# A change to a kernel

A Trainium2 kernel in Tile. Each change is traced through the code before it is run; then its result is given, and at the end why.

## The inputs

From the reference program:

~~~python
kernel_name = 'mk_sandwich_d2_jaxref_r8_893c63'
~~~

The reference program's inputs, by name, type and shape:

~~~text
L0_attn_x: float32 [4, 512, 256]
L0_attn_A_log: float32 [256, 16]
L0_attn_D: float32 [256]
L0_attn_W_xproj: float32 [96, 256]
L0_attn_W_dt: float32 [256, 64]
L0_attn_b_dt: float32 [256]
L0_ffn_gamma: float32 [256]
L0_ffn_beta: float32 [256]
L0_ffn_weight: float32 [256, 256]
L0_ffn_bias: float32 [256]
L0_ffn_alpha: float32 [256]
L1_attn_W_delta: float32 [256, 128]
L1_attn_W_dt: float32 [128, 256]
L1_attn_b_dt: float32 [256]
L1_attn_W_B: float32 [256, 16]
L1_attn_W_C: float32 [256, 16]
L1_attn_A_log: float32 [256, 16]
L1_attn_D: float32 [256]
L1_ffn_gate_w: float32 [16, 256]
L1_ffn_w1: float32 [16, 176, 256]
L1_ffn_w2: float32 [16, 256, 176]
L1_ffn_w3: float32 [16, 176, 256]
L1_ffn_sw1: float32 [352, 256]
L1_ffn_sw2: float32 [256, 352]
L1_ffn_sw3: float32 [352, 256]
~~~

## The kernel

This version passes the check below.

~~~python
from contextlib import ExitStack
import numpy as np
import concourse.bacc as bacc
import concourse.bass as bass
import concourse.tile as tile
from concourse import mybir
from concourse._compat import with_exitstack
from concourse.bass_utils import run_bass_kernel_spmd
from concourse.masks import make_identity
F32 = mybir.dt.float32
BF16 = mybir.dt.bfloat16
I32 = mybir.dt.int32
U32 = mybir.dt.uint32
AF = mybir.ActivationFunctionType
ALU = mybir.AluOpType
AX = mybir.AxisListType
PSUM = bass.MemoryType.PSUM
DRAM = bass.MemoryType.DRAM
P = 128
NB = 4
L = 512
D = 256
NS = 16
TB = L // P
T = NB * L
NE = 16
NI = 176
CI = 88
SI = 352
EPS = 1e-5
ACT_SET_EXP_LN = 6
GROUPS = ((0, 1), (2, 3))
BB_ENG = ("act", "dve", "act", "dve")
P_DVE = (5, 11)
H_BUFS = 3
BB_BUFS = 2
ORDER = ((0, 0), (0, 1), (0, 2), (1, 0), (1, 1), (0, 3), (1, 2), (1, 3))
MID = 1
DIRECT = (((2, 5, 8, 11, 14),) * NB, ((2, 5, 8, 11, 14),) * NB)
P_BUFS = 2
@with_exitstack
def tile_block(
    ctx: ExitStack,
    tc: tile.TileContext,
    x,
    a_A_log,
    a_D,
    a_W_xproj,
    a_W_dt,
    a_b_dt,
    f_gamma,
    f_beta,
    f_weight,
    f_bias,
    f_alpha,
    c_W_delta,
    c_W_dt,
    c_b_dt,
    c_W_B,
    c_W_C,
    c_A_log,
    c_D,
    m_gate,
    m_w1,
    m_w2,
    m_w3,
    m_sw1,
    m_sw2,
    m_sw3,
    out,
):
    nc = tc.nc
    nc.scalar.add_instruction(
        mybir.InstLoadActFuncSet(
            name=nc.get_next_instruction_name(),
            engine=mybir.EngineType.Activation,
            act_func_set_id=ACT_SET_EXP_LN,
        )
    )
    xf = x.flatten_outer_dims()
    of = out.flatten_outer_dims()
    const = ctx.enter_context(tc.tile_pool(name="const", bufs=1))
    work = ctx.enter_context(tc.tile_pool(name="work", bufs=2))
    small = ctx.enter_context(tc.tile_pool(name="small", bufs=4))
    ps = ctx.enter_context(tc.tile_pool(name="ps", bufs=2, space=PSUM))
    psb = ctx.enter_context(tc.tile_pool(name="psb", bufs=2, space=PSUM))
    psy = ctx.enter_context(tc.tile_pool(name="psy", bufs=1, space=PSUM))
    dram = ctx.enter_context(tc.tile_pool(name="dram", bufs=1, space=DRAM))
    def pmo(name):
        return ps.tile([P, 512], F32, tag="mo", name=name)
    def pmm(name):
        return ps.tile([P, 512], F32, tag="mm", name=name)
    xres = const.tile([P, NB * TB, D], F32, tag="xres", name="xres")
    def load_x(b):
        nc.sync.dma_start(
            xres[:, b * TB : (b + 1) * TB, :],
            xf[b * L : (b + 1) * L, :].rearrange("(k p) d -> p k d", p=P),
        )
    load_x(0)
    ident = const.tile([P, P], F32, tag="ident", name="ident")
    make_identity(nc, ident)
    identb = const.tile([P, P], BF16, tag="identb", name="identb")
    nc.vector.tensor_copy(identb, ident)
    zer = const.tile([1, 512], BF16, tag="zer", name="zer")
    nc.gpsimd.memset(zer, 0.0)
    epst = const.tile([P, 1], F32, tag="epst", name="epst")
    nc.gpsimd.memset(epst, EPS)
    def load_cols(src, name, eng):
        t = const.tile([P, 2], F32, tag=name, name=name)
        eng.dma_start(t, src.rearrange("(h p) -> p h", p=P))
        return t
    def load_A(src, name, eng):
        t = const.tile([P, 2, NS], F32, tag=name, name=name)
        eng.dma_start(t, src.rearrange("(h p) n -> p h n", p=P))
        nc.scalar.activation(t, t, AF.Exp)
        nc.vector.tensor_scalar_mul(t, t, -1.0)
        return t
    def stage(shape, name, tag):
        if tag == "wexp":
            return work.tile(shape, F32, tag="xm", name=name, bufs=2)
        if tag == "wexp2":
            return work.tile(shape, F32, tag="w2n", name=name, bufs=1)
        return work.tile(shape, F32, tag="z", name=name, bufs=2)
    wx_n = stage([96, D], "wx_n", "wsmall")
    nc.sync.dma_start(wx_n, a_W_xproj)
    wdt_n = stage([P, 2, 64], "wdt_n", "wsmall")
    nc.sync.dma_start(wdt_n, a_W_dt.rearrange("(h p) r -> p h r", p=P))
    bdt0 = load_cols(a_b_dt, "bdt0", nc.sync)
    A0 = load_A(a_A_log, "A0", nc.sync)
    D0 = load_cols(a_D, "D0", nc.sync)
    wxT = const.tile([P, 2, 96], F32, tag="wxT", name="wxT")
    pt = pmm("pt_wx")
    for c in range(2):
        nc.tensor.transpose(
            pt[:, c * 96 : (c + 1) * 96], wx_n[:, c * P : (c + 1) * P], ident[:96, :96]
        )
    nc.vector.tensor_copy(wxT, pt[:, :192].rearrange("p (c e) -> p c e", c=2))
    wdtT0 = const.tile([64, D], F32, tag="wdtT0", name="wdtT0")
    pt = pmm("pt_wdt")
    for h in range(2):
        nc.tensor.transpose(pt[:64, h * P : (h + 1) * P], wdt_n[:, h, :], ident)
    nc.vector.tensor_copy(wdtT0, pt[:64, :D])
    wdel = const.tile([P, 2, P], F32, tag="wdel", name="wdel")
    wbc = const.tile([P, 2, 2 * NS], F32, tag="wbc", name="wbc")
    wdt1 = const.tile([P, D], F32, tag="wdt1", name="wdt1")
    load_x(1)
    load_x(2)
    load_x(3)
    def ln_stats(srcs, name):
        k = len(srcs)
        st = small.tile([P, TB, 6], F32, tag="st", name=f"st_{name}")
        mv = small.tile([P, TB, 2], F32, tag="mv", name=f"mv_{name}")
        for i, s in enumerate(srcs):
            nc.vector.bn_stats(st[:, i, :], s)
            nc.vector.bn_aggr(mv[:, i, :], st[:, i, :])
        return mv, rstd(mv[:, :k, 1], name, k)
    def rstd(var, name, k):
        r0 = small.tile([P, TB], F32, tag="r0", name=f"r0_{name}")
        nc.scalar.activation(r0[:, :k], var, AF.Ln, bias=epst)
        nc.scalar.activation(r0[:, :k], r0[:, :k], AF.Exp, scale=-0.5)
        t = small.tile([P, TB], F32, tag="nt", name=f"nt_{name}")
        rs = small.tile([P, TB], F32, tag="rs", name=f"rs_{name}")
        nc.vector.scalar_tensor_tensor(t[:, :k], var, EPS, r0[:, :k], ALU.add, ALU.mult)
        nc.vector.tensor_tensor(t[:, :k], t[:, :k], r0[:, :k], ALU.mult)
        nc.vector.tensor_scalar(t[:, :k], t[:, :k], -0.5, 1.5, ALU.mult, ALU.add)
        nc.vector.tensor_tensor(rs[:, :k], r0[:, :k], t[:, :k], ALU.mult)
        return rs
    def ln_apply(dst, src, mv, rs, i):
        nc.vector.tensor_scalar(
            dst, src, mv[:, i, 0:1], rs[:, i : i + 1], ALU.subtract, ALU.mult
        )
    def layernorm(src, name, tag="t4", bufs=3):
        mv, rs = ln_stats([src[:, i, :] for i in range(TB)], name)
        xn = work.tile([P, TB, D], F32, tag=tag, name=f"xn_{name}", bufs=bufs)
        for i in range(TB):
            ln_apply(xn[:, i, :], src[:, i, :], mv, rs, i)
        return xn
    def to_dmajor(xn, name, tag="xnT", copy_eng=("act", "dve")):
        xnT = work.tile([P, 2, L], F32, tag=tag, name=f"{tag}_{name}")
        for h in range(2):
            pt = pmm(f"pt_{name}_{h}")
            for i in range(TB):
                nc.tensor.transpose(
                    pt[:, i * P : (i + 1) * P], xn[:, i, h * P : (h + 1) * P], ident
                )
            if copy_eng[h] == "act":
                nc.scalar.copy(xnT[:, h, :], pt)
            else:
                nc.vector.tensor_copy(xnT[:, h, :], pt)
        return xnT
    def residual_ln(ysb, b, name):
        mv, rs = ln_stats([ysb[:, i, :] for i in range(TB)], name)
        for i in range(TB):
            ln_apply(ysb[:, i, :], ysb[:, i, :], mv, rs, i)
            xi = xres[:, b * TB + i, :]
            nc.vector.tensor_tensor(xi, xi, ysb[:, i, :], ALU.add)
    cdram = dram.tile([2, NB, 2 * NS, L], F32, tag="cdram", name="cdram")
    last_cb = [None]
    class Attn:
        pass
    def attn_prep(l, b):
        s = Attn()
        nm = f"{l}_{b}"
        xb = xres[:, b * TB : (b + 1) * TB, :]
        xn = layernorm(xb, f"a{nm}")
        xnT = to_dmajor(xn, f"a{nm}")
        pj = pmm(f"pj_{nm}")
        if l == 0:
            for c in range(2):
                nc.tensor.matmul(
                    pj[:96, :], wxT[:, c, :], xnT[:, c, :], start=(c == 0), stop=(c == 1)
                )
            pjs = work.tile([96, L], F32, tag="pjs", name=f"pjs_{nm}", bufs=1)
            nc.scalar.copy(pjs, pj[:96, :])
            r_in, wdt, kr = pjs[:64, :], wdtT0, 64
            bc0 = 64
            bcs = pjs
        else:
            for c in range(2):
                nc.tensor.matmul(
                    pj, wdel[:, c, :], xnT[:, c, :], start=(c == 0), stop=(c == 1)
                )
            rs_ = work.tile([P, L], F32, tag="rjs", name=f"rjs_{nm}", bufs=1)
            nc.scalar.copy(rs_, pj)
            pb = pmm(f"pb_{nm}")
            for c in range(2):
                nc.tensor.matmul(
                    pb[:32, :], wbc[:, c, :], xnT[:, c, :], start=(c == 0), stop=(c == 1)
                )
            bcs = work.tile([96, L], F32, tag="pjs", name=f"pjs_{nm}", bufs=1)
            nc.scalar.copy(bcs[:32, :], pb[:32, :])
            r_in, wdt, kr = rs_, wdt1, P
            bc0 = 0
        nc.sync.dma_start(cdram[l, b], bcs[bc0 : bc0 + 2 * NS, :])
        pB = pmm(f"pB_{nm}")
        for i in range(TB):
            nc.tensor.transpose(
                pB[:, i * 32 : (i + 1) * 32],
                bcs[bc0 : bc0 + 32, i * P : (i + 1) * P],
                ident[bc0 : bc0 + 32, bc0 : bc0 + 32],
            )
        s.Btok = work.tile([P, TB, 32], F32, tag="Btok", name=f"Btok_{nm}")
        nc.scalar.copy(s.Btok, pB[:, : TB * 32].rearrange("p (k e) -> p k e", k=TB))
        bdt = bdt0 if l == 0 else bdt1
        s.dtT = work.tile([P, 2, L], F32, tag="dtT", name=f"dtT_{nm}")
        uT = work.tile([P, 2, L], F32, tag="uT", name=f"uT_{nm}", bufs=2)
        s.uT = uT
        for h in range(2):
            pz = pmm(f"pz_{nm}_{h}")
            nc.tensor.matmul(
                pz, wdt[:kr, h * P : (h + 1) * P], r_in, start=True, stop=True
            )
            bh = bdt[:, h : h + 1]
            w = work.tile([P, L], F32, tag="spw", name=f"spw_{nm}_{h}", bufs=1)
            u = work.tile([P, L], F32, tag="spu", name=f"spu_{nm}_{h}", bufs=1)
            dth = s.dtT[:, h, :]
            nc.scalar.activation(w, pz, AF.Abs, bias=bh)
            nc.scalar.activation(w, w, AF.Exp, scale=-1.0)
            nc.scalar.activation(dth, pz, AF.Relu, bias=bh)
            nc.vector.tensor_scalar(u, w, 1.0, None, ALU.add)
            nc.vector.scalar_tensor_tensor(w, u, -1.0, w, ALU.add, ALU.subtract)
            nc.scalar.activation(u, u, AF.Ln)
            nc.vector.tensor_tensor(u, u, w, ALU.subtract)
            nc.vector.tensor_tensor(dth, dth, u, ALU.add)
            nc.vector.tensor_tensor(uT[:, h, :], dth, xnT[:, h, :], ALU.mult)
        s.u = work.tile([P, TB, D], F32, tag="u", name=f"u_{nm}")
        for k in range(2):
            pu = pmm(f"pu_{nm}_{k}")
            for i in range(2):
                for h in range(2):
                    tb = 2 * k + i
                    nc.tensor.transpose(
                        pu[:, i * D + h * P : i * D + (h + 1) * P],
                        uT[:, h, tb * P : (tb + 1) * P],
                        ident,
                    )
            nc.scalar.copy(
                s.u[:, 2 * k : 2 * k + 2, :], pu.rearrange("p (i d) -> p i d", i=2)
            )
        Dl = D0 if l == 0 else D1
        s.xD = xnT
        for h in range(2):
            nc.vector.tensor_scalar_mul(xnT[:, h, :], xnT[:, h, :], Dl[:, h : h + 1])
        s.A = A0 if l == 0 else A1
        return s
    def attn_scan(l, b, s, mid, mid2, fil):
        nm = f"{l}_{b}"
        py = psy.tile([P, TB, D], F32, tag="y", name=f"py_{nm}")
        pyf = py.rearrange("p k d -> p (k d)")
        for k in range(2):
            nc.tensor.matmul(
                pyf[:, k * 512 : (k + 1) * 512],
                zer[:, :P],
                zer,
                start=True,
                stop=False,
                skip_group_check=True,
            )
        def acc(src, h):
            for i in range(TB):
                nc.tensor.matmul(
                    py[:, i, h * P : (h + 1) * P],
                    src[:, i * P : (i + 1) * P],
                    ident,
                    start=False,
                    stop=False,
                    is_transpose=True,
                    skip_group_check=True,
                )
        for h in range(2):
            acc(s.xD[:, h, :], h)
        NCH = 2
        cb = None
        hh2 = [None, None]
        for n in range(NS):
            if n == MID:
                mid()
            if n == 8:
                mid2()
            fil(1)
            if n % NCH == 0:
                cb = work.tile([P, NCH, L], F32, tag="cb", name=f"cb_{nm}_{n}", bufs=3)
                last_cb[0] = nc.sync.dma_start(
                    cb, cdram[l, b, NS + n : NS + n + NCH, :].partition_broadcast(P)
                ).ins
            direct = n in DIRECT[l][b]
            if direct:
                bd = work.tile([P, 2, L], F32, tag="bd", name=f"bd_{nm}_{n}", bufs=2)
                bc = work.tile([P, L], F32, tag="bc", name=f"bc_{nm}_{n}", bufs=2)
                nc.sync.dma_start(bc, cdram[l, b, n, :].partition_broadcast(P))
                nc.gpsimd.tensor_tensor(
                    bd, s.uT, bc[:, None, :].to_broadcast([P, 2, L]), ALU.mult
                )
            else:
                bb = work.tile([P, TB, D], F32, tag="bb", name=f"bb_{nm}_{n}", bufs=BB_BUFS)
                for i in range(TB):
                    sc = s.Btok[:, i, n : n + 1]
                    if BB_ENG[i] == "act":
                        nc.scalar.activation(
                            bb[:, i, :], s.u[:, i, :], AF.Copy, scale=sc
                        )
                    else:
                        nc.vector.tensor_scalar_mul(bb[:, i, :], s.u[:, i, :], sc)
            for h in range(2):
                if n % 2 == 0:
                    hh2[h] = work.tile(
                        [P, 2, L], F32, tag="h", name=f"h_{nm}_{n}_{h}", bufs=H_BUFS
                    )
                pb = psb.tile([P, L], F32, tag="pb", name=f"pb_{nm}_{n}_{h}")
                if direct:
                    a, bx = pb, bd[:, h, :]
                else:
                    for i in range(TB):
                        nc.tensor.transpose(
                            pb[:, i * P : (i + 1) * P],
                            bb[:, i, h * P : (h + 1) * P],
                            ident,
                        )
                    a = work.tile([P, L], F32, tag="a", name=f"a_{nm}_{n}_{h}", bufs=3)
                    bx = pb
                nc.scalar.activation(
                    a, s.dtT[:, h, :], AF.Exp, scale=s.A[:, h, n : n + 1]
                )
                nc.vector.tensor_tensor_scan(
                    hh2[h][:, n % 2, :], a, bx, 0.0, ALU.mult, ALU.add
                )
            if n % 2 == 1:
                for h in range(2):
                    pr = work.tile(
                        [P, 2, L], F32, tag="p", name=f"p_{nm}_{n}_{h}", bufs=P_BUFS
                    )
                    eng = nc.vector if (n - 1 + h) in P_DVE else nc.gpsimd
                    eng.tensor_tensor(pr, hh2[h], cb, ALU.mult)
                    acc(pr[:, 0, :], h)
                    acc(pr[:, 1, :], h)
        ysb = work.tile([P, TB, D], F32, tag="t4", name=f"ysb_{nm}", bufs=3)
        for k in range(2):
            nc.scalar.copy(
                ysb[:, 2 * k : 2 * k + 2, :], py[:, 2 * k : 2 * k + 2, :]
            )
        return ysb
    def ffn0(b):
        nm = f"f{b}"
        xb = xres[:, b * TB : (b + 1) * TB, :]
        mv, rs = ln_stats([xb[:, i, :] for i in range(TB)], nm)
        v2 = small.tile([P, TB], F32, tag="v2", name=f"v2_{nm}")
        nc.vector.tensor_tensor(v2, rs, rs, ALU.mult)
        nc.vector.tensor_tensor(v2, v2, mv[:, :, 1], ALU.mult)
        rs2 = rstd(v2, nm + "i", TB)
        nc.vector.tensor_tensor(rs, rs, rs2, ALU.mult)
        xn = work.tile([P, TB, D], F32, tag="t4", name=f"xn_{nm}", bufs=3)
        for i in range(TB):
            ln_apply(xn[:, i, :], xb[:, i, :], mv, rs, i)
        sT = work.tile([P, 2, L], BF16, tag="sT", name=f"sT_{nm}", bufs=1)
        for h in range(2):
            pt = pmm(f"pt_{nm}_{h}")
            for i in range(TB):
                nc.tensor.transpose(
                    pt[:, i * P : (i + 1) * P], xn[:, i, h * P : (h + 1) * P], ident
                )
            nc.scalar.activation(
                sT[:, h, :], pt, AF.Sign, bias=fbet[:, h : h + 1], scale=fgam[:, h : h + 1]
            )
        ysb = work.tile([P, TB, D], F32, tag="t4", name=f"ysb_{nm}", bufs=3)
        for k in range(2):
            po = pmm(f"po_{nm}_{k}")
            for i in range(2):
                tb = 2 * k + i
                for c in range(2):
                    nc.tensor.matmul(
                        po[:, i * D : (i + 1) * D],
                        sT[:, c, tb * P : (tb + 1) * P],
                        swT[:, c, :],
                        start=(c == 0),
                        stop=(c == 1),
                    )
            yk = ysb[:, 2 * k : 2 * k + 2, :]
            nc.vector.tensor_tensor(
                yk,
                po.rearrange("p (i d) -> p i d", i=2),
                fbias[:, None, :].to_broadcast([P, 2, D]),
                ALU.add,
            )
            nc.vector.tensor_tensor(
                yk, yk, falph[:, None, :].to_broadcast([P, 2, D]), ALU.mult
            )
        residual_ln(ysb, b, nm + "o")
    def prep_ffn0():
        g = load_cols(f_gamma, "fgam", nc.sync)
        be = load_cols(f_beta, "fbet", nc.sync)
        bi = const.tile([P, D], F32, tag="fbias", name="fbias")
        nc.sync.dma_start(bi, f_bias.partition_broadcast(P))
        al = const.tile([P, D], F32, tag="falph", name="falph")
        nc.sync.dma_start(al, f_alpha.partition_broadcast(P))
        wn = stage([P, 2, D], "fw_n", "wsmall")
        nc.sync.dma_start(wn, f_weight.rearrange("(h p) i -> p h i", p=P))
        st = small.tile([P, 2, 6], F32, tag="fst", name="fst", bufs=1)
        mv = small.tile([P, 2, 2], F32, tag="fmv", name="fmv", bufs=1)
        sg = work.tile([P, 2, D], BF16, tag="sT", name="fsg", bufs=1)
        for h in range(2):
            nc.vector.bn_stats(st[:, h, :], wn[:, h, :])
            nc.vector.bn_aggr(mv[:, h, :], st[:, h, :])
            nc.vector.tensor_scalar(
                wn[:, h, :], wn[:, h, :], mv[:, h, 0:1], None, ALU.subtract
            )
            nc.scalar.activation(sg[:, h, :], wn[:, h, :], AF.Sign)
        w = const.tile([P, 2, D], BF16, tag="swT", name="swT")
        for c in range(2):
            pt = ps.tile([P, 1024], BF16, tag="mm", name=f"pt_fw{c}")
            for h in range(2):
                nc.tensor.transpose(
                    pt[:, h * P : (h + 1) * P], sg[:, h, c * P : (c + 1) * P], identb
                )
            nc.vector.tensor_copy(w[:, c, :], pt[:, :D])
        return g, be, bi, al, w
    def prep_attn1():
        b = load_cols(c_b_dt, "bdt1", nc.sync)
        A = load_A(c_A_log, "A1", nc.sync)
        d = load_cols(c_D, "D1", nc.sync)
        nc.sync.dma_start(wdel, c_W_delta.rearrange("(h p) r -> p h r", p=P))
        nc.sync.dma_start(wbc[:, :, :NS], c_W_B.rearrange("(h p) n -> p h n", p=P))
        nc.sync.dma_start(wbc[:, :, NS:], c_W_C.rearrange("(h p) n -> p h n", p=P))
        nc.sync.dma_start(wdt1, c_W_dt)
        return b, A, d
    s00 = attn_prep(0, 0)
    fgam, fbet, fbias, falph, swT = prep_ffn0()
    bdt1, A1, D1 = prep_attn1()
    gT = const.tile([P, 2, NE], F32, tag="gT", name="gT")
    w13d = dram.tile([NE, P, 2 * SI], F32, tag="w13d", name="w13d")
    w2d = dram.tile([NE, CI, 2 * D], F32, tag="w2d", name="w2d")
    s13 = const.tile([P, 2, 2, SI], F32, tag="s13", name="s13")
    s2T = const.tile([P, 3, D], F32, tag="s2T", name="s2T")
    SCH = ((0, 128), (128, 128), (256, 96))
    def prep_gate():
        g = stage([NE, D], "g_n", "wsmall")
        nc.sync.dma_start(g, m_gate)
        pt = pmm("pt_g")
        for c in range(2):
            nc.tensor.transpose(
                pt[:, c * NE : (c + 1) * NE], g[:, c * P : (c + 1) * P], ident[:NE, :NE]
            )
        nc.vector.tensor_copy(gT, pt[:, : 2 * NE].rearrange("p (c e) -> p c e", c=2))
    def prep_expert(e):
        wn = stage([CI, 4, D], f"wn{e}", "wexp")
        nc.sync.dma_start(wn[:, 0:2, :], m_w1[e].rearrange("(k p) d -> p k d", p=CI))
        nc.sync.dma_start(wn[:, 2:4, :], m_w3[e].rearrange("(k p) d -> p k d", p=CI))
        w2n = stage([P, 2, NI], f"w2n{e}", "wexp2")
        nc.sync.dma_start(w2n, m_w2[e].rearrange("(h p) i -> p h i", p=P))
        wt = work.tile([P, 2, SI], F32, tag="w13", name=f"w13s{e}", bufs=3)
        w2t = work.tile([CI, 2, D], F32, tag="w2", name=f"w2s{e}", bufs=3)
        for c in range(2):
            pt = pmo(f"pt_w{e}_{c}")
            for k in range(4):
                nc.tensor.transpose(
                    pt[:, k * CI : (k + 1) * CI],
                    wn[:, k, c * P : (c + 1) * P],
                    ident[:CI, :CI],
                )
            if c == 0:
                nc.scalar.copy(wt[:, c, :], pt[:, :SI])
            else:
                nc.vector.tensor_copy(wt[:, c, :], pt[:, :SI])
        pt = pmo(f"pt_w2{e}")
        for k in range(2):
            for h in range(2):
                nc.tensor.transpose(
                    pt[:CI, k * D + h * P : k * D + (h + 1) * P],
                    w2n[:, h, k * CI : (k + 1) * CI],
                    ident,
                )
        nc.scalar.copy(w2t, pt[:CI, :].rearrange("p (k d) -> p k d", k=2))
        nc.sync.dma_start(w13d[e], wt.rearrange("p c f -> p (c f)"))
        nc.sync.dma_start(w2d[e], w2t.rearrange("p c f -> p (c f)"))
    def prep_shared():
        for w, src in ((0, m_sw1), (1, m_sw3)):
            wn = stage([P, 3, D], f"sn{w}", "wexp")
            nc.sync.dma_start(
                wn[:, 0:2, :], src[0:256, :].rearrange("(k p) d -> p k d", p=P)
            )
            nc.sync.dma_start(wn[:96, 2, :], src[256:352, :])
            for c in range(2):
                pt = pmo(f"pt_s{w}_{c}")
                for k, (o, n) in enumerate(SCH):
                    nc.tensor.transpose(
                        pt[:, o : o + n], wn[:n, k, c * P : (c + 1) * P], ident[:n, :n]
                    )
                nc.vector.tensor_copy(s13[:, c, w, :], pt[:, :SI])
        wn = stage([P, 2, SI], "sn2", "wexp")
        nc.sync.dma_start(wn, m_sw2.rearrange("(h p) i -> p h i", p=P))
        for k, (o, n) in enumerate(SCH):
            pt = pmo(f"pt_s2_{k}")
            for h in range(2):
                nc.tensor.transpose(
                    pt[:n, h * P : (h + 1) * P], wn[:, h, o : o + n], ident
                )
            nc.vector.tensor_copy(s2T[:n, k, :], pt[:n, :D])
    iota16 = const.tile([P, NE], F32, tag="iota16", name="iota16")
    nc.gpsimd.iota(
        iota16,
        [[1, NE]],
        base=0,
        channel_multiplier=0,
        allow_small_or_imprecise_dtypes=True,
    )
    tri = const.tile([P, P], BF16, tag="tri", name="tri")
    ones = const.tile([P, P], BF16, tag="ones", name="ones")
    nc.gpsimd.memset(ones, 1.0)
    nc.gpsimd.affine_select(
        tri,
        ones,
        pattern=[[1, P]],
        compare_op=ALU.is_gt,
        fill=0.0,
        base=0,
        channel_multiplier=-1,
    )
    NTMAX = max(len(g) * L * 2 // P + NE - 1 for g in GROUPS)
    iota128 = const.tile([1, NTMAX], F32, tag="iota128", name="iota128")
    nc.gpsimd.iota(
        iota128,
        [[P, NTMAX]],
        base=0,
        channel_multiplier=0,
        allow_small_or_imprecise_dtypes=True,
    )
    onesf = const.tile([P, NE], F32, tag="onesf", name="onesf")
    nc.gpsimd.memset(onesf, 1.0)
    xs_d, ys_d = [], []
    zrow = const.tile([P, D], F32, tag="zrow", name="zrow")
    nc.gpsimd.memset(zrow, 0.0)
    for gi, g in enumerate(GROUPS):
        nt = len(g) * L * 2 // P + NE - 1
        xd = dram.tile([nt * P, D], F32, tag=f"xs{gi}", name=f"xs{gi}")
        yd = dram.tile([nt * P, D], F32, tag=f"ys{gi}", name=f"ys{gi}")
        xs_d.append(xd)
        ys_d.append(yd)
    zero_ins = {}
    def after(later, earlier):
        tc.add_manual_dep(
            later.ins,
            earlier.ins.name,
            mybir.DependencyInfo(mybir.DependencyClass.Sync, mybir.DependencyReason.DATA),
            reason="rows of the slot buffer",
        )
    def zero_slots(gi):
        nt = len(GROUPS[gi]) * L * 2 // P + NE - 1
        with tc.issue_after(last_cb[0]):
            zero_ins[gi] = nc.sync.dma_start(
                xs_d[gi].rearrange("(k p) d -> p k d", p=P),
                zrow[:, None, :].to_broadcast([P, nt, D]),
            )
    def moe_pre(b, st):
        nm = f"m{b}"
        xb = xres[:, b * TB : (b + 1) * TB, :]
        xn = layernorm(xb, nm, tag="xm", bufs=2)
        st.xn[b] = xn
        tT = to_dmajor(xn, nm, tag="xnT")
        pl = pmm(f"pl_{nm}")
        for i in range(TB):
            for c in range(2):
                nc.tensor.matmul(
                    pl[:, i * NE : (i + 1) * NE],
                    tT[:, c, i * P : (i + 1) * P],
                    gT[:, c, :],
                    start=(c == 0),
                    stop=(c == 1),
                )
        j0 = st.bs.index(b) * TB
        lg = st.lg[:, j0 : j0 + TB, :]
        nc.vector.tensor_copy(lg, pl[:, : TB * NE].rearrange("p (k e) -> p k e", k=TB))
        for i in range(TB):
            nc.vector.max(st.m8[:, j0 + i, :], lg[:, i, :])
            nc.vector.max_index(st.i8[:, j0 + i, :], st.m8[:, j0 + i, :], lg[:, i, :])
        return tT
    def shared(b, tT):
        nm = f"s{b}"
        hT = work.tile([P, 3, L], F32, tag="shT", name=f"shT_{nm}", bufs=1)
        for k, (o, n) in enumerate(SCH):
            p1 = pmo(f"p1_{nm}_{k}")
            p3 = pmo(f"p3_{nm}_{k}")
            for w, pp in ((0, p1), (1, p3)):
                for c in range(2):
                    nc.tensor.matmul(
                        pp[:n, :],
                        s13[:, c, w, o : o + n],
                        tT[:, c, :],
                        start=(c == 0),
                        stop=(c == 1),
                    )
            g = hT[:n, k, :]
            nc.scalar.activation(g, p1[:n, :], AF.Exp, scale=-1.0)
            nc.scalar.activation(g, g, AF.Ln, bias=1.0)
            nc.scalar.activation(g, g, AF.Exp, scale=-1.0)
            nc.vector.tensor_tensor(g, p1[:n, :], g, ALU.mult)
            nc.vector.tensor_tensor(g, p3[:n, :], g, ALU.mult)
        z = work.tile([P, TB, D], F32, tag="z", name=f"z_{nm}", bufs=2)
        for k2 in range(2):
            pz = pmo(f"pzz_{nm}_{k2}")
            for i in range(2):
                tb = 2 * k2 + i
                for k, (o, n) in enumerate(SCH):
                    nc.tensor.matmul(
                        pz[:, i * D : (i + 1) * D],
                        hT[:n, k, tb * P : (tb + 1) * P],
                        s2T[:n, k, :],
                        start=(k == 0),
                        stop=(k == 2),
                    )
            nc.scalar.copy(
                z[:, 2 * k2 : 2 * k2 + 2, :], pz.rearrange("p (i d) -> p i d", i=2)
            )
        return z
    class Moe:
        pass
    def moe_group(gi):
        st = Moe()
        st.bs = list(GROUPS[gi])
        st.nb = len(st.bs)
        st.xn = {}
        J = st.nb * TB
        st.J = J
        st.lg = work.tile([P, J, NE], F32, tag="lg", name=f"lg{gi}", bufs=1)
        st.m8 = work.tile([P, J, 8], F32, tag="m8", name=f"m8{gi}", bufs=1)
        st.i8 = work.tile([P, J, 8], U32, tag="i8", name=f"i8{gi}", bufs=1)
        st.z = {}
        st.scat = []
        return st
    def moe_route(gi, st):
        J = st.J
        nt = J * 2 + NE - 1
        mx = st.m8[:, :, 0:1]
        ex = work.tile([P, J, NE], F32, tag="ex", name=f"ex{gi}", bufs=1)
        nc.vector.tensor_tensor(ex, st.lg, mx.to_broadcast([P, J, NE]), ALU.subtract)
        nc.scalar.activation(ex, ex, AF.Exp)
        sm = work.tile([P, J], F32, tag="sm", name=f"sm{gi}", bufs=1)
        nc.vector.reduce_sum(sm, ex, axis=AX.X)
        nc.vector.reciprocal(sm, sm)
        st.w = work.tile([P, J, 2], F32, tag="wk", name=f"wk{gi}", bufs=2)
        nc.vector.tensor_tensor(
            st.w, st.m8[:, :, 0:2], mx.to_broadcast([P, J, 2]), ALU.subtract
        )
        nc.scalar.activation(st.w, st.w, AF.Exp)
        nc.vector.tensor_tensor(
            st.w, st.w, sm[:, :, None].to_broadcast([P, J, 2]), ALU.mult
        )
        fi = work.tile([P, J, 2], F32, tag="fi", name=f"fi{gi}", bufs=1)
        nc.vector.tensor_copy(fi, st.i8[:, :, 0:2])
        oh = work.tile([P, J, 2, NE], F32, tag="oh", name=f"oh{gi}", bufs=1)
        nc.vector.tensor_tensor(
            oh,
            iota16[:, None, None, :].to_broadcast([P, J, 2, NE]),
            fi[:, :, :, None].to_broadcast([P, J, 2, NE]),
            ALU.is_equal,
        )
        mk = work.tile([P, J, NE], BF16, tag="mk", name=f"mk{gi}", bufs=1)
        nc.vector.tensor_tensor(mk, oh[:, :, 0, :], oh[:, :, 1, :], ALU.add)
        cm = work.tile([P, J, NE], BF16, tag="cm", name=f"cm{gi}", bufs=1)
        nc.vector.tensor_copy(cm[:, 0, :], mk[:, 0, :])
        for j in range(1, J):
            nc.vector.tensor_tensor(cm[:, j, :], cm[:, j - 1, :], mk[:, j, :], ALU.add)
        pr = pmm(f"pr{gi}")
        for j in range(J):
            sl = pr[:, j * NE : (j + 1) * NE]
            nc.tensor.matmul(sl, tri, mk[:, j, :], start=True, stop=(j == 0))
            if j:
                nc.tensor.matmul(sl, ones, cm[:, j - 1, :], start=False, stop=True)
        pc = pmm(f"pc{gi}")
        nc.tensor.matmul(pc[:, :NE], ones, cm[:, J - 1, :], start=True, stop=True)
        ci = work.tile([P, NE], I32, tag="ci", name=f"ci{gi}", bufs=1)
        nc.vector.tensor_scalar(ci, pc[:, :NE], 127.0, None, ALU.add)
        nc.vector.tensor_scalar(
            ci, ci, 7, 7, ALU.arith_shift_right, ALU.logical_shift_left
        )
        pad = work.tile([P, NE], F32, tag="pad", name=f"pad{gi}", bufs=1)
        nc.vector.tensor_copy(pad, ci)
        bend = work.tile([P, NE], F32, tag="bend", name=f"bend{gi}", bufs=1)
        nc.vector.tensor_tensor_scan(bend, onesf, pad, 0.0, ALU.mult, ALU.add)
        nc.vector.tensor_tensor(pad, bend, pad, ALU.subtract)
        pos = work.tile([P, J, NE], F32, tag="ex", name=f"pos{gi}", bufs=1)
        nc.vector.tensor_tensor(
            pos,
            pr[:, : J * NE].rearrange("p (j e) -> p j e", j=J),
            pad[:, None, :].to_broadcast([P, J, NE]),
            ALU.add,
        )
        nc.vector.tensor_tensor(
            oh, oh, pos[:, :, None, :].to_broadcast([P, J, 2, NE]), ALU.mult
        )
        nc.vector.reduce_sum(fi, oh, axis=AX.X)
        st.slot = work.tile([P, J, 2], U32, tag="slot", name=f"slot{gi}", bufs=2)
        nc.vector.tensor_copy(st.slot, fi)
        cmp = work.tile([1, nt, NE], F32, tag="shT", name=f"cmp{gi}", bufs=1)
        nc.vector.tensor_tensor(
            cmp,
            bend[0:1, None, :].to_broadcast([1, nt, NE]),
            iota128[:, :nt, None].to_broadcast([1, nt, NE]),
            ALU.is_le,
        )
        te = work.tile([1, nt], F32, tag="te", name=f"te{gi}", bufs=1)
        nc.vector.reduce_sum(te, cmp, axis=AX.X)
        st.te = work.tile([1, nt], I32, tag="tei", name=f"tei{gi}", bufs=2)
        nc.vector.tensor_scalar(st.te, te, float(NE - 1), None, ALU.min)
        for j in range(J):
            b = st.bs[j // TB]
            for k in range(2):
                sc = nc.gpsimd.indirect_dma_start(
                    xs_d[gi],
                    bass.IndirectOffsetOnAxis(ap=st.slot[:, j, k : k + 1], axis=0),
                    st.xn[b][:, j % TB, :],
                    None,
                )
                tc.declare_no_dep(sc.ins, group=f"sc{gi}", reason="rows are distinct")
                tc.add_to_no_dep_group(f"sc{gi}", sc.ins)
                after(sc, zero_ins[gi])
                st.scat.append(sc)
    def moe_tile(gi, st, i, tail):
        nm = f"t{gi}_{i}"
        xe = work.tile([P, D], F32, tag="xe", name=f"xe_{nm}", bufs=2)
        ld = nc.sync.dma_start(xe, xs_d[gi][i * P : (i + 1) * P, :])
        for sc in st.scat:
            after(ld, sc)
        e = nc.sync.value_load(st.te[0:1, i : i + 1], min_val=0, max_val=NE - 1)
        wt = work.tile([P, 2, SI], F32, tag="w13", name=f"w13_{nm}", bufs=3)
        nc.sync.dma_start(
            wt.rearrange("p c f -> p (c f)"),
            w13d[bass.ds(e, 1)].rearrange("a p f -> (a p) f"),
        )
        w2t = work.tile([CI, 2, D], F32, tag="w2", name=f"w2_{nm}", bufs=3)
        nc.sync.dma_start(
            w2t.rearrange("p c f -> p (c f)"),
            w2d[bass.ds(e, 1)].rearrange("a p f -> (a p) f"),
        )
        if tail and i % 4 == 2:
            pa = pmm(f"pa_{nm}")
            pc = pmm(f"pc_{nm}")
        elif tail and i % 4 == 1:
            pa = psb.tile([P, L], F32, tag="pb", name=f"pa_{nm}")
            pc = psb.tile([P, L], F32, tag="pb", name=f"pc_{nm}")
        elif tail and i % 4 == 3:
            py = psy.tile([P, TB, D], F32, tag="y", name=f"pac_{nm}")
            pa = py[:, 0:2, :].rearrange("p k d -> p (k d)")
            pc = py[:, 2:4, :].rearrange("p k d -> p (k d)")
        else:
            pa = pmo(f"pa_{nm}")
            pc = pmo(f"pc_{nm}")
        pt = pa[:, :D]
        pt2 = pa[:, D:]
        ph = pc
        po = pc
        for c in range(2):
            nc.tensor.transpose(
                pt[:, c * P : (c + 1) * P], xe[:, c * P : (c + 1) * P], ident
            )
        xeT = work.tile([P, 2, P], F32, tag="xeT", name=f"xeT_{nm}", bufs=3)
        nc.scalar.copy(xeT, pt[:, :D].rearrange("p (c t) -> p c t", c=2))
        for c in range(2):
            nc.tensor.matmul(
                ph[:, :SI],
                xeT[:, c, :],
                wt[:, c, :],
                start=(c == 0),
                stop=(c == 1),
            )
        g = work.tile([P, NI], F32, tag="ge", name=f"ge_{nm}", bufs=2)
        nc.scalar.activation(g, ph[:, :NI], AF.Exp, scale=-1.0)
        nc.scalar.activation(g, g, AF.Ln, bias=1.0)
        nc.scalar.activation(g, g, AF.Exp, scale=-1.0)
        nc.vector.tensor_tensor(g, ph[:, :NI], g, ALU.mult)
        nc.vector.tensor_tensor(g, ph[:, NI:SI], g, ALU.mult)
        for c in range(2):
            nc.tensor.transpose(
                pt2[:CI, c * P : (c + 1) * P], g[:, c * CI : (c + 1) * CI], ident
            )
        hT = work.tile([CI, 2, P], F32, tag="hTe", name=f"hTe_{nm}", bufs=2)
        nc.scalar.copy(hT, pt2[:CI, :D].rearrange("p (c t) -> p c t", c=2))
        for c in range(2):
            nc.tensor.matmul(
                po[:, :D],
                hT[:, c, :],
                w2t[:, c, :],
                start=(c == 0),
                stop=(c == 1),
            )
        ye = work.tile([P, D], F32, tag="ye", name=f"ye_{nm}", bufs=2)
        nc.scalar.copy(ye, po[:, :D])
        nc.sync.dma_start(ys_d[gi][i * P : (i + 1) * P, :], ye)
    def moe_combine(gi, st, b):
        nm = f"c{b}"
        z = st.z[b]
        j0 = st.bs.index(b) * TB
        for i in range(TB):
            gs = []
            for k in range(2):
                g = work.tile([P, D], F32, tag=f"gy{k}", name=f"gy{k}_{nm}_{i}", bufs=2)
                nc.gpsimd.indirect_dma_start(
                    g,
                    None,
                    ys_d[gi],
                    bass.IndirectOffsetOnAxis(ap=st.slot[:, j0 + i, k : k + 1], axis=0),
                )
                gs.append(g)
            for k in range(2):
                nc.vector.scalar_tensor_tensor(
                    z[:, i, :],
                    gs[k],
                    st.w[:, j0 + i, k : k + 1],
                    z[:, i, :],
                    ALU.mult,
                    ALU.add,
                )
        residual_ln(z, b, nm)
        nc.sync.dma_start(
            of[b * L : (b + 1) * L, :].rearrange("(k p) d -> p k d", p=P),
            xres[:, b * TB : (b + 1) * TB, :],
        )
    prep = {(0, 0): s00}
    groups = [moe_group(gi) for gi in range(len(GROUPS))]
    of_batch = {b: gi for gi, g in enumerate(GROUPS) for b in g}
    order = ORDER
    pend = []
    fill = []
    def filler(k):
        for _ in range(min(k, len(fill))):
            fill.pop(0)()
    def next_prep(idx):
        if idx + 1 < len(order):
            l, b = order[idx + 1]
            if (l, b) not in prep:
                prep[(l, b)] = attn_prep(l, b)
    def extra(idx):
        if idx == 0:
            prep_gate()
            prep_shared()
        if idx < 4:
            for e in range(4 * idx, 4 * idx + 4):
                prep_expert(e)
        if idx in (1, 2):
            zero_slots(idx - 1)
    for idx, (l, b) in enumerate(order):
        def mid(idx=idx):
            while pend:
                pend.pop(0)()
            next_prep(idx)
        def mid2(idx=idx):
            extra(idx)
        ysb = attn_scan(l, b, prep.pop((l, b)), mid, mid2, filler)
        def post(l=l, b=b, ysb=ysb):
            residual_ln(ysb, b, f"a{l}_{b}")
            if l == 0:
                ffn0(b)
            else:
                gi = of_batch[b]
                st = groups[gi]
                tT = moe_pre(b, st)
                st.z[b] = shared(b, tT)
                if b == GROUPS[gi][-1]:
                    moe_route(gi, st)
                    for i in range(st.J * 2 + NE - 1):
                        fill.append(lambda i=i: moe_tile(gi, st, i, gi == len(GROUPS) - 1))
                    for bb_ in st.bs:
                        fill.append(lambda b=bb_: moe_combine(gi, st, b))
        pend.append(post)
    while pend:
        pend.pop(0)()
    filler(len(fill))
_INS = (
    "L0_attn_x",
    "L0_attn_A_log",
    "L0_attn_D",
    "L0_attn_W_xproj",
    "L0_attn_W_dt",
    "L0_attn_b_dt",
    "L0_ffn_gamma",
    "L0_ffn_beta",
    "L0_ffn_weight",
    "L0_ffn_bias",
    "L0_ffn_alpha",
    "L1_attn_W_delta",
    "L1_attn_W_dt",
    "L1_attn_b_dt",
    "L1_attn_W_B",
    "L1_attn_W_C",
    "L1_attn_A_log",
    "L1_attn_D",
    "L1_ffn_gate_w",
    "L1_ffn_w1",
    "L1_ffn_w2",
    "L1_ffn_w3",
    "L1_ffn_sw1",
    "L1_ffn_sw2",
    "L1_ffn_sw3",
)
def kernel(**inputs):
    arrays = {k: np.ascontiguousarray(np.asarray(inputs[k])) for k in _INS}
    nc = bacc.Bacc("TRN2", target_bir_lowering=False, num_devices=1)
    aps = [
        nc.dram_tensor(
            k, list(arrays[k].shape), mybir.dt.from_np(arrays[k].dtype), kind="ExternalInput"
        ).ap()
        for k in _INS
    ]
    out = nc.dram_tensor("out_0_dram", [NB, L, D], F32, kind="ExternalOutput").ap()
    with tile.TileContext(nc) as tc:
        tile_block(tc, *aps, out)
    res = run_bass_kernel_spmd(nc, [arrays], core_ids=[0])
    return res.results[0]["out_0_dram"]
TC_ARGS = {"schedule_with_timeline_sim": True}
~~~

## The check

Each version is built for the chip and then run in the instruction-level simulator with its race detector on. The run must end, and the outputs must be finite and agree with the reference within bounds. A version can fail by a data race, a semaphore race, a deadlock, NaN or inf, wrong values, a read of memory that it has not written, or a refusal by the build. The simulator fills memory that was never written with NaN and refuses most reads of bytes that still belong to an earlier tile. Tile gives a tile its slot at its first write; tiles of one tag take their slots in the order in which the code first writes them, while other ready work may be reordered; a deadlock over slots is found when the kernel is built.

## Change 1, to the kernel above

~~~diff
--- before.py
+++ after.py
@@ -33,6 +33,7 @@
 BB_ENG = ("act", "dve", "act", "dve")
 P_DVE = (5, 11)
 H_BUFS = 3
+W_BUFS = 3
 BB_BUFS = 2
 ORDER = ((0, 0), (0, 1), (0, 2), (1, 0), (1, 1), (0, 3), (1, 2), (1, 3))
 MID = 1
@@ -82,12 +83,15 @@
     const = ctx.enter_context(tc.tile_pool(name="const", bufs=1))
     work = ctx.enter_context(tc.tile_pool(name="work", bufs=2))
     small = ctx.enter_context(tc.tile_pool(name="small", bufs=4))
-    ps = ctx.enter_context(tc.tile_pool(name="ps", bufs=2, space=PSUM))
+    ps = ctx.enter_context(tc.tile_pool(name="ps", bufs=1, space=PSUM))
+    psm = ctx.enter_context(tc.tile_pool(name="psm", bufs=1, space=PSUM))
     psb = ctx.enter_context(tc.tile_pool(name="psb", bufs=2, space=PSUM))
     psy = ctx.enter_context(tc.tile_pool(name="psy", bufs=1, space=PSUM))
     dram = ctx.enter_context(tc.tile_pool(name="dram", bufs=1, space=DRAM))
-    def pmo(name):
-        return ps.tile([P, 512], F32, tag="mo", name=name)
+    def pmo(name, wide=False):
+        t = psm.tile([P, 2, 512], F32, tag="mo2", name=name)
+        t = t.rearrange("p a b -> p (a b)")
+        return t if wide else t[:, :512]
     def pmm(name):
         return ps.tile([P, 512], F32, tag="mm", name=name)
     xres = const.tile([P, NB * TB, D], F32, tag="xres", name="xres")
@@ -319,7 +323,7 @@
                 mid2()
             fil(1)
             if n % NCH == 0:
-                cb = work.tile([P, NCH, L], F32, tag="cb", name=f"cb_{nm}_{n}", bufs=3)
+                cb = work.tile([P, NCH, L], F32, tag="cb", name=f"cb_{nm}_{n}", bufs=2)
                 last_cb[0] = nc.sync.dma_start(
                     cb, cdram[l, b, NS + n : NS + n + NCH, :].partition_broadcast(P)
                 ).ins
@@ -391,7 +395,7 @@
         xn = work.tile([P, TB, D], F32, tag="t4", name=f"xn_{nm}", bufs=3)
         for i in range(TB):
             ln_apply(xn[:, i, :], xb[:, i, :], mv, rs, i)
-        sT = work.tile([P, 2, L], BF16, tag="sT", name=f"sT_{nm}", bufs=1)
+        sT = work.tile([P, 2, L], BF16, tag="rjs", name=f"sT_{nm}", bufs=1)
         for h in range(2):
             pt = pmm(f"pt_{nm}_{h}")
             for i in range(TB):
@@ -436,7 +440,7 @@
         nc.sync.dma_start(wn, f_weight.rearrange("(h p) i -> p h i", p=P))
         st = small.tile([P, 2, 6], F32, tag="fst", name="fst", bufs=1)
         mv = small.tile([P, 2, 2], F32, tag="fmv", name="fmv", bufs=1)
-        sg = work.tile([P, 2, D], BF16, tag="sT", name="fsg", bufs=1)
+        sg = work.tile([P, 2, D], BF16, tag="rjs", name="fsg", bufs=1)
         for h in range(2):
             nc.vector.bn_stats(st[:, h, :], wn[:, h, :])
             nc.vector.bn_aggr(mv[:, h, :], st[:, h, :])
@@ -486,8 +490,8 @@
         nc.sync.dma_start(wn[:, 2:4, :], m_w3[e].rearrange("(k p) d -> p k d", p=CI))
         w2n = stage([P, 2, NI], f"w2n{e}", "wexp2")
         nc.sync.dma_start(w2n, m_w2[e].rearrange("(h p) i -> p h i", p=P))
-        wt = work.tile([P, 2, SI], F32, tag="w13", name=f"w13s{e}", bufs=3)
-        w2t = work.tile([CI, 2, D], F32, tag="w2", name=f"w2s{e}", bufs=3)
+        wt = work.tile([P, 2, SI], F32, tag="w13", name=f"w13s{e}", bufs=W_BUFS)
+        w2t = work.tile([CI, 2, D], F32, tag="w2", name=f"w2s{e}", bufs=W_BUFS)
         for c in range(2):
             pt = pmo(f"pt_w{e}_{c}")
             for k in range(4):
@@ -616,8 +620,9 @@
         nm = f"s{b}"
         hT = work.tile([P, 3, L], F32, tag="shT", name=f"shT_{nm}", bufs=1)
         for k, (o, n) in enumerate(SCH):
-            p1 = pmo(f"p1_{nm}_{k}")
-            p3 = pmo(f"p3_{nm}_{k}")
+            p13 = pmo(f"p1_{nm}_{k}", True)
+            p1 = p13[:, :512]
+            p3 = p13[:, 512:]
             for w, pp in ((0, p1), (1, p3)):
                 for c in range(2):
                     nc.tensor.matmul(
@@ -704,10 +709,10 @@
             nc.tensor.matmul(sl, tri, mk[:, j, :], start=True, stop=(j == 0))
             if j:
                 nc.tensor.matmul(sl, ones, cm[:, j - 1, :], start=False, stop=True)
-        pc = pmm(f"pc{gi}")
-        nc.tensor.matmul(pc[:, :NE], ones, cm[:, J - 1, :], start=True, stop=True)
+        pc = pr[:, J * NE : (J + 1) * NE]
+        nc.tensor.matmul(pc, ones, cm[:, J - 1, :], start=True, stop=True)
         ci = work.tile([P, NE], I32, tag="ci", name=f"ci{gi}", bufs=1)
-        nc.vector.tensor_scalar(ci, pc[:, :NE], 127.0, None, ALU.add)
+        nc.vector.tensor_scalar(ci, pc, 127.0, None, ALU.add)
         nc.vector.tensor_scalar(
             ci, ci, 7, 7, ALU.arith_shift_right, ALU.logical_shift_left
         )
@@ -753,77 +758,90 @@
                 tc.add_to_no_dep_group(f"sc{gi}", sc.ins)
                 after(sc, zero_ins[gi])
                 st.scat.append(sc)
-    def moe_tile(gi, st, i, tail):
+    def moe_pair(gi, st, i, kk, tail):
         nm = f"t{gi}_{i}"
-        xe = work.tile([P, D], F32, tag="xe", name=f"xe_{nm}", bufs=2)
-        ld = nc.sync.dma_start(xe, xs_d[gi][i * P : (i + 1) * P, :])
+        xe = work.tile([P, 2, D], F32, tag="xe", name=f"xe_{nm}", bufs=2)
+        ld = nc.sync.dma_start(
+            xe[:, :kk, :],
+            xs_d[gi][i * P : (i + kk) * P, :].rearrange("(k p) d -> p k d", p=P),
+        )
         for sc in st.scat:
             after(ld, sc)
-        e = nc.sync.value_load(st.te[0:1, i : i + 1], min_val=0, max_val=NE - 1)
-        wt = work.tile([P, 2, SI], F32, tag="w13", name=f"w13_{nm}", bufs=3)
-        nc.sync.dma_start(
-            wt.rearrange("p c f -> p (c f)"),
-            w13d[bass.ds(e, 1)].rearrange("a p f -> (a p) f"),
-        )
-        w2t = work.tile([CI, 2, D], F32, tag="w2", name=f"w2_{nm}", bufs=3)
-        nc.sync.dma_start(
-            w2t.rearrange("p c f -> p (c f)"),
-            w2d[bass.ds(e, 1)].rearrange("a p f -> (a p) f"),
-        )
+        wts, w2s = [], []
+        for k in range(kk):
+            e = nc.sync.value_load(
+                st.te[0:1, i + k : i + k + 1], min_val=0, max_val=NE - 1
+            )
+            wt = work.tile([P, 2, SI], F32, tag="w13", name=f"w13_{nm}_{k}", bufs=W_BUFS)
+            nc.sync.dma_start(
+                wt.rearrange("p c f -> p (c f)"),
+                w13d[bass.ds(e, 1)].rearrange("a p f -> (a p) f"),
+            )
+            w2t = work.tile([CI, 2, D], F32, tag="w2", name=f"w2_{nm}_{k}", bufs=W_BUFS)
+            nc.sync.dma_start(
+                w2t.rearrange("p c f -> p (c f)"),
+                w2d[bass.ds(e, 1)].rearrange("a p f -> (a p) f"),
+            )
+            wts.append(wt)
+            w2s.append(w2t)
         if tail and i % 4 == 2:
             pa = pmm(f"pa_{nm}")
-            pc = pmm(f"pc_{nm}")
-        elif tail and i % 4 == 1:
-            pa = psb.tile([P, L], F32, tag="pb", name=f"pa_{nm}")
-            pc = psb.tile([P, L], F32, tag="pb", name=f"pc_{nm}")
-        elif tail and i % 4 == 3:
-            py = psy.tile([P, TB, D], F32, tag="y", name=f"pac_{nm}")
-            pa = py[:, 0:2, :].rearrange("p k d -> p (k d)")
-            pc = py[:, 2:4, :].rearrange("p k d -> p (k d)")
+            pc = psy.tile([P, TB, D], F32, tag="y", name=f"pc_{nm}")
+            pc = pc.rearrange("p (k a) d -> p k (a d)", k=2)
         else:
-            pa = pmo(f"pa_{nm}")
-            pc = pmo(f"pc_{nm}")
-        pt = pa[:, :D]
-        pt2 = pa[:, D:]
-        ph = pc
-        po = pc
-        for c in range(2):
-            nc.tensor.transpose(
-                pt[:, c * P : (c + 1) * P], xe[:, c * P : (c + 1) * P], ident
-            )
-        xeT = work.tile([P, 2, P], F32, tag="xeT", name=f"xeT_{nm}", bufs=3)
-        nc.scalar.copy(xeT, pt[:, :D].rearrange("p (c t) -> p c t", c=2))
-        for c in range(2):
-            nc.tensor.matmul(
-                ph[:, :SI],
-                xeT[:, c, :],
-                wt[:, c, :],
-                start=(c == 0),
-                stop=(c == 1),
-            )
-        g = work.tile([P, NI], F32, tag="ge", name=f"ge_{nm}", bufs=2)
-        nc.scalar.activation(g, ph[:, :NI], AF.Exp, scale=-1.0)
-        nc.scalar.activation(g, g, AF.Ln, bias=1.0)
-        nc.scalar.activation(g, g, AF.Exp, scale=-1.0)
-        nc.vector.tensor_tensor(g, ph[:, :NI], g, ALU.mult)
-        nc.vector.tensor_tensor(g, ph[:, NI:SI], g, ALU.mult)
-        for c in range(2):
-            nc.tensor.transpose(
-                pt2[:CI, c * P : (c + 1) * P], g[:, c * CI : (c + 1) * CI], ident
-            )
-        hT = work.tile([CI, 2, P], F32, tag="hTe", name=f"hTe_{nm}", bufs=2)
-        nc.scalar.copy(hT, pt2[:CI, :D].rearrange("p (c t) -> p c t", c=2))
-        for c in range(2):
-            nc.tensor.matmul(
-                po[:, :D],
-                hT[:, c, :],
-                w2t[:, c, :],
-                start=(c == 0),
-                stop=(c == 1),
-            )
-        ye = work.tile([P, D], F32, tag="ye", name=f"ye_{nm}", bufs=2)
-        nc.scalar.copy(ye, po[:, :D])
-        nc.sync.dma_start(ys_d[gi][i * P : (i + 1) * P, :], ye)
+            pa = ps.tile([P, 512], F32, tag="mo", name=f"pa_{nm}")
+            pc = psm.tile([P, 2, 512], F32, tag="mo2", name=f"pc_{nm}")
+        for k in range(kk):
+            for c in range(2):
+                o = (2 * k + c) * P
+                nc.tensor.transpose(
+                    pa[:, o : o + P], xe[:, k, c * P : (c + 1) * P], ident
+                )
+        xeT = work.tile([P, 2, 2, P], F32, tag="xeT", name=f"xeT_{nm}", bufs=2)
+        nc.scalar.copy(
+            xeT[:, :kk], pa[:, : kk * D].rearrange("p (k c t) -> p k c t", k=kk, c=2)
+        )
+        for k in range(kk):
+            for c in range(2):
+                nc.tensor.matmul(
+                    pc[:, k, :SI],
+                    xeT[:, k, c, :],
+                    wts[k][:, c, :],
+                    start=(c == 0),
+                    stop=(c == 1),
+                )
+        g = work.tile([P, 2, NI], F32, tag="ge", name=f"ge_{nm}", bufs=2)
+        gk = g[:, :kk, :]
+        nc.scalar.activation(gk, pc[:, :kk, :NI], AF.Exp, scale=-1.0)
+        nc.scalar.activation(gk, gk, AF.Ln, bias=1.0)
+        nc.scalar.activation(gk, gk, AF.Exp, scale=-1.0)
+        nc.vector.tensor_tensor(gk, pc[:, :kk, :NI], gk, ALU.mult)
+        nc.vector.tensor_tensor(gk, pc[:, :kk, NI:SI], gk, ALU.mult)
+        for k in range(kk):
+            for c in range(2):
+                o = (2 * k + c) * P
+                nc.tensor.transpose(
+                    pa[:CI, o : o + P], g[:, k, c * CI : (c + 1) * CI], ident
+                )
+        hT = work.tile([CI, 2, 2, P], F32, tag="hTe", name=f"hTe_{nm}", bufs=2)
+        nc.scalar.copy(
+            hT[:, :kk], pa[:CI, : kk * D].rearrange("p (k c t) -> p k c t", k=kk, c=2)
+        )
+        for k in range(kk):
+            for c in range(2):
+                nc.tensor.matmul(
+                    pc[:, k, :D],
+                    hT[:, k, c, :],
+                    w2s[k][:, c, :],
+                    start=(c == 0),
+                    stop=(c == 1),
+                )
+        ye = work.tile([P, 2, D], F32, tag="ye", name=f"ye_{nm}", bufs=1)
+        nc.scalar.copy(ye[:, :kk, :], pc[:, :kk, :D])
+        nc.sync.dma_start(
+            ys_d[gi][i * P : (i + kk) * P, :].rearrange("(k p) d -> p k d", p=P),
+            ye[:, :kk, :],
+        )
     def moe_combine(gi, st, b):
         nm = f"c{b}"
         z = st.z[b]
@@ -895,8 +913,13 @@
                 st.z[b] = shared(b, tT)
                 if b == GROUPS[gi][-1]:
                     moe_route(gi, st)
-                    for i in range(st.J * 2 + NE - 1):
-                        fill.append(lambda i=i: moe_tile(gi, st, i, gi == len(GROUPS) - 1))
+                    nt = st.J * 2 + NE - 1
+                    for i in range(0, nt, 2):
+                        fill.append(
+                            lambda i=i: moe_pair(
+                                gi, st, i, min(2, nt - i), gi == len(GROUPS) - 1
+                            )
+                        )
                     for bb_ in st.bs:
                         fill.append(lambda b=bb_: moe_combine(gi, st, b))
         pend.append(post)
~~~

### Trace

1. The hunks, in order.
- `W_BUFS = 3` replaces the literal 3 on tags `w13` and `w2`.
- Pool `ps` goes from 2 slots per tag to 1. A new PSUM pool `psm` has `bufs=1`. `pmo` now returns a `[P, 2, 512]` tile of tag `mo2`, whole or its first 512 columns.
- Tag `cb` goes from 3 slots to 2.
- `sT` and `fsg` move from tag `sT` to tag `rjs`, which has one slot and also holds `rs_`.
- `prep_expert` uses `W_BUFS`, with the same value.
- In `shared`, `p1` and `p3` become the two halves of one `mo2` tile.
- In `moe_route`, `pc` becomes columns `J*NE:(J+1)*NE` of `pr`.
- `moe_tile` becomes `moe_pair`, with `kk` slot tiles per call. `xe`, `xeT`, `ge`, `hTe` and `ye` double in size, `xeT` has 2 slots and `ye` has 1. PSUM comes from `mm` and `y`, or from `mo` and `mo2`.
- The fill list steps `i` by 2 with `kk = min(2, nt - i)`.

2. PSUM total. Before, `mo` took 2 banks, `mm` 2, `pb` 2 and `y` 2, which is 8. After, `mo` takes 1, `mm` 1, `mo2` 2, `pb` 2 and `y` 2, which is again 8. The bf16 tile `[P, 1024]` of tag `mm` is 2048 bytes, one bank.

3. SBUF growth per partition, in bytes.
- `cb`: 4096 × (2 − 3) = −4096.
- Tag `sT` disappears: −2048. `rjs` stays at 2048, because `sT` is 2 × 512 × 2 = 2048 and `rs_` is 512 × 4 = 2048.
- `xe`: 2048 to 4096, +2048.
- `xeT`: 3072 to 4096, +1024.
- `ge`: 1408 to 2816, +1408.
- `hTe`: 2048 to 4096, +2048.
- `ye`: 2048 to 2048, no change.
The net is +384 bytes, so the full sum is skipped.

4. Does a single `mm` slot deadlock inside `attn_prep`? Each tile needs all its readers to come before the next tile's first write. `pt_wx` and `pt_wdt` are each copied out at once. In `to_dmajor` each `pt` is copied in its own trip. For `l == 1`, `pj` is read only by `nc.scalar.copy(rs_, pj)`, which precedes the `pb` matmuls. `pB` is read by the `Btok` copy. `pz` is last read by the `AF.Relu` activation in its own `h` trip, and `pu` is read in its own `k` trip. No two of these tiles are live together.

5. The same question for the other `mm` users. In `ffn0`, `pt` is read by `AF.Sign` and `po` by the `ALU.add` in the same trip. `pl` is copied to `lg`. The old `moe_route` wrote `pc` before `pos` read `pr`, and `pos` depends on `pad`, which depends on `pc`. That would cycle with one slot, but `pc = pr[:, J * NE : (J + 1) * NE]` removes the second tile.

6. Does the `start=True` on the new `pc` harm `pr`? With J = 8, `pr` uses columns 0 to 127 and `pc` uses 128 to 143 of one bank. The Trainium skill, in "PSUM — Partial Sum Buffer", says that a first matmul clears the written-bits of the bank and leaves the data. The same page warns against two groups open in one bank. The group for j = 7 ends with `start=False, stop=True` before the `pc` matmul, and no accumulating matmul follows. The finished sums remain for `pos` to read.

7. Single `mo2` slot. In `prep_expert` and `prep_shared`, each `pt` is copied before the next `pmo` call. In `shared`, `p13` holds `p1` in its first bank and `p3` in its second. Each output is `[n, 512]`, exactly one bank, with its own `start=(c == 0)`. The two products into `g` read it before trip k+1, and `pz` is copied in its own trip.

8. Tag `rjs`. The write order is `fsg`, `sT_f0` (mid of idx 1), `sT_f1` and then `rjs_1_0` (mid of idx 2, where `pend` runs before `next_prep`), `sT_f2` and then `rjs_1_1`, and so on. `sg` is last read by the `pt_fw` transposes. `sT` is last read by the `po` matmuls, and `rs_` by the `pz` matmuls, each inside the function that wrote it. Can `rjs` and `mm` cycle? The `Sign` into `sT` holds `mm` while it needs `rjs`, and the earlier `rs_` was released by `pz` matmuls, which come earlier in the order of `mm` tiles. No cycle forms.

9. Tag `cb` with 2 slots. The tile written at n = 0 is read by `eng.tensor_tensor(pr, hh2[h], cb, ALU.mult)` at n = 1. The tile at n = 4 reuses its slot, and n = 14 reuses the slot of n = 10, which was read at n = 11. Every release precedes the write in program order.

10. `moe_pair` indices. nt = 8 × 2 + 15 = 31, so i runs over 0, 2, …, 30, which is 16 calls. At i = 0 the call loads rows 0 to 255 and `te` entries 0 and 1. At i = 16 it loads rows 2048 to 2303. At i = 30, kk = 1, so it loads rows 3840 to 3967 and `te[30]`, the last of 31 × 128 = 3968 rows. All rows of `ys_d` are written. The closure reads `nt` from the `post` call that defined it.

11. Unwritten reads at kk = 1. The `xeT` copy reads `pa[:, :256]`, which the transposes at o = 0 and 128 write. `gk` reads `pc[:, :1, :NI]` and `NI:SI`, inside the written `:SI`. The `hT` copy reads `pa[:CI, :256]`, and `ye` is read only as `[:, :kk, :]`. With kk = 2 the offsets 0, 128, 256 and 384 fill all 512 columns.

12. Banks in the pair. `pc[:, k, :SI]` has 352 columns in bank k, and the `y` view `"p (k a) d -> p k (a d)"` also gives 512 floats per k. The activations and products now read across two banks in one instruction. The Trainium skill, in "Advanced Engine Details and Errata", says that trn2 permits this. Each VectorE product has one PSUM input. The second transposes overwrite `pa` after the `xeT` copy. The second matmuls overwrite `pc[:, k, :D]` with `start=(c == 0)`, and they depend through `hT` on `g`, which follows the last reads of `pc`.

13. Slots in the pair. Two `w13` and two `w2` tiles are live, with 3 slots each. The second weight of the next pair needs a slot from this pair, whose readers depend only on earlier loads. Group 0 routes at the mid of idx 5, so its 16 pairs and 2 combines run in scans 5 and 6 with `tail` false. They use `mo` and `mo2` and do not touch the `y` tile held by the scan. `shared(2)` at the mid of idx 7 comes after them. Group 1 routes after the last scan, so `y` is free once the `ysb` copies are done, and `mm` is free once `pos` has read `pr`. The ordering against the scatters is kept by `after(ld, sc)`.

14. Weighing. No step found a fault. PSUM totals 8 banks, each single-slot tag holds one live tile at a time, and the odd last pair reads only written bytes. The riskiest new access is the `pc` matmul inside the bank of `pr`. It is closed by the preceding `start=False, stop=True` for j = 7, after which nothing accumulates there. The residual risks are the 384 extra bytes of SBUF and a slot cycle under reordering. The forecast is a pass.

Verdict before the run: it passes the check (chance of passing: 77 in 100).

### Result

The version passed the check.

## Why change 1 passed

A near version deadlocked:

~~~text
DeadlockException: Deadlock detected!
Tile pc0_4367 (needed by I-4368, InstMatmult from kernel.py::713) is waiting for a slot of tag 'mm' of pool 'ps' (bufs=1); all of that tag's slots are held by pr0_4351.
Tile py_1_3_6749 (needed by I-6750, InstMatmult from kernel.py::295) is waiting for a slot of tag 'y' of pool 'psy' (bufs=1); all of that tag's slots are held by py_1_2_5871.
If the tiles on a line above must be live at the same time, raise bufs= for their tag or give some of them another tag.
  line 966, in kernel: with tile.TileContext(nc) as tc:
~~~

From that version to this one:

~~~diff
--- before.py
+++ after.py
@@ -710,8 +710,8 @@
             if j:
                 nc.tensor.matmul(sl, ones, cm[:, j - 1, :], start=False, stop=True)
-        pc = pmm(f"pc{gi}")
-        nc.tensor.matmul(pc[:, :NE], ones, cm[:, J - 1, :], start=True, stop=True)
+        pc = pr[:, J * NE : (J + 1) * NE]
+        nc.tensor.matmul(pc, ones, cm[:, J - 1, :], start=True, stop=True)
         ci = work.tile([P, NE], I32, tag="ci", name=f"ci{gi}", bufs=1)
-        nc.vector.tensor_scalar(ci, pc[:, :NE], 127.0, None, ALU.add)
+        nc.vector.tensor_scalar(ci, pc, 127.0, None, ALU.add)
         nc.vector.tensor_scalar(
             ci, ci, 7, 7, ALU.arith_shift_right, ALU.logical_shift_left
~~~

The weak place is tag `mm`, cut to one slot by `tc.tile_pool(name="ps", bufs=1, space=PSUM)`. The rule that decides the case is that tiles of one tag that must be live together cannot share its one slot; the message suggests more slots or another tag, and this version removes the second tile instead.

In `moe_route`, `pr` is held until `pos` reads `pr[:, : J * NE]`. `pos` also needs `pad`, which comes from `ci`, which reads `pc`. In the near version `pc = pmm(f"pc{gi}")` is a second `mm` tile. `pc0_4367` waits for the slot of `pr0_4351`, and `pr0_4351` cannot be released before `pc0_4367` is written. The original kernel has the same line, and `bufs=2` on `ps` protected it.

The `y` line of the message is likely a consequence. `attn_prep(1, 2)` follows `moe_route` and needs `mm`, so the scan holding `py_1_2_5871` never finishes. The build found the cycle, so no program was produced.

`pc = pr[:, J * NE : (J + 1) * NE]` removes the second tile. With J = 8 it takes columns 128 to 143, beside columns 0 to 127 of `pr`. The Trainium skill, in "PSUM — Partial Sum Buffer", says that a first matmul clears the written-bits of the bank and keeps the data. All groups in `pr` are complete by then, and nothing accumulates there afterwards. On a chip this version is not run.

The trace in hindsight. Step 5 decided it: it traced the cycle from `pc` through `pad` to `pos` and `pr` under one `mm` slot and quoted the closing line. The near version's message names that pair. Step 14 ranked the written-bits of that bank as the main risk, while the near run shows the slot cycle as the demonstrated one.

The counts hold on recount: 8 banks, +384 bytes, nt = 31, 16 pairs, 3968 rows. Step 3 skipped the SBUF total, so the fit was open until the build accepted it. The result also settles the doubt about a slot cycle, since Tile finds those while building.

To carry over. When a pool or tag drops to one slot, list every tile of that tag and check that each tile's last reader does not depend on a later tile of the same tag. If the later result is moved into spare columns of the same PSUM bank, check that no accumulating matmul of an earlier group follows its first matmul.
